# A change to a kernel

A Trainium2 kernel in raw Bass. Each change is traced through the code before it is run; then its result is given, and at the end why.

## The inputs

The reference program's inputs, by name, type and shape:

~~~text
x: float32 [8, 64, 256]
ctx_1024: float32 [8, 1024, 256]
mask_BxSxS2_ik1: int32 [8, 64, 1024]
L0_xattn_w_q: float32 [256, 256]
L0_xattn_w_k: float32 [256, 256]
L0_xattn_w_v: float32 [256, 256]
L0_xattn_w_o: float32 [256, 256]
L0_xattn_b_q: float32 [256]
L0_xattn_b_k: float32 [256]
L0_xattn_b_v: float32 [256]
L0_xattn_b_o: float32 [256]
L0_attn_log_dt: float32 [256, 1]
L0_attn_inv_w_real: float32 [256, 16]
L0_attn_w_imaginary: float32 [256, 16]
L0_attn_B: float32 [256, 16, 2]
L0_attn_P: float32 [1, 256, 16, 2]
L0_attn_C: float32 [256, 16, 2]
L0_attn_D: float32 [256]
L0_ffn_keys: float32 [16, 256]
L0_ffn_w1: float32 [16, 1024, 256]
L0_ffn_b1: float32 [16, 1024]
L0_ffn_w2: float32 [16, 256, 1024]
L0_ffn_b2: float32 [16, 256]
L0_ffn_rw: float32 [16, 256]
L0_ffn_rb: float32 [16]
L1_xattn_gamma: float32 [256]
L1_xattn_beta: float32 [256]
L1_attn_W_in: float32 [1024, 256]
L1_attn_W_out: float32 [256, 512]
L1_attn_W_sB: float32 [16, 512]
L1_attn_W_sC: float32 [16, 512]
L1_attn_W_sD1: float32 [128, 512]
L1_attn_W_sD2: float32 [512, 128]
L1_attn_conv_w: float32 [512, 1, 4]
L1_attn_conv_b: float32 [512]
L1_attn_A_param: float32 [512, 16]
L1_attn_D_param: float32 [512]
L1_ffn_gate_w: float32 [8, 256]
L1_ffn_wg: float32 [8, 128, 256]
L1_ffn_wu: float32 [8, 128, 256]
L1_ffn_wd: float32 [8, 256, 128]
L1_ffn_sg: float32 [128, 256]
L1_ffn_su: float32 [128, 256]
L1_ffn_sd: float32 [256, 128]
~~~

## The kernel

This version passes the check below. Parts that the changes do not touch are left out, as marked.

~~~python
from contextlib import ExitStack
import concourse.bass as bass
import numpy as np
from concourse import mybir
F32 = mybir.dt.float32
F32R = mybir.dt.float32r
I32 = mybir.dt.int32
ACT = mybir.ActivationFunctionType
ALU = mybir.AluOpType
AX = mybir.AxisListType
P = 128
B, S, D = 8, 64, 256
KEYS = 1024
# ... lines 14 to 17 left out
HEADS, DH = 16, 16
HPC = HEADS // DC
PAIRS, PAIR_W = HPC // 2, 2 * DH
EPS = 1e-5
NSTATE, MODES = 16, 5
# ... lines 23 to 31 left out
UNITS = FC
GS = 2
# ... lines 34 to 37 left out
KEYS_AT, VALUES_AT, NEXT_KEYS_AT = (0, 2), (1, 3, 4, 6), (5, 7)
G_BANKS, EARLY_B, EARLY_C = (3, 4, 5, 0), 4, 3
X_BANKS, X1_BANKS = (6, 7), (4, 5)
STACKS = D // 64
STAGE_AT, PHASE_AT, PLAN_END = 51 * 1024, 83 * 1024, 207 * 1024
def columns(widths):
    at, out = 0, {}
# ... lines 45 to 48 left out
FIRST, FIRST_W = columns([("wq", DC * 2 * D), ("bq", STACKS), ("wk", DC * D), ("bk", DC), ("wv", DC * D)])
TABLE, TABLE_W = columns([
    ("ident", P), ("quad", 4), ("pick", PAIR_W), ("before0", E0 * E0),
    ("before1", ROUTED1 * ROUTED1), ("ar", MODES), ("ai", MODES), ("cr", MODES), ("ci", MODES),
    ("alpha", B * MODES), ("beta", B * MODES), ("ones", P), ("minus_half", TC), ("minus_one", DC * MODES)])
LATER, LATER_W = columns([
# ... lines 55 to 59 left out
ROWS, ROWS_W = columns([("bv", D), ("bo", D), ("gamma", D), ("beta", D), ("rb", E0)])
# ... lines 61 to 65 left out
        self.eng, self.sem, self.count = eng, sem, 0
# ... lines 67 to 79 left out
def build(nc, d, out):
    ctx = ExitStack()
    with ctx:
        names = set()
        def sem(name):
            assert name not in names
            names.add(name)
            return ctx.enter_context(nc.semaphore(name))
# ... lines 88 to 99 left out
        rows = sb("common", "rows", [P, ROWS_W])
        b2 = sb("common", "b2", [E0, D])
        X = sb("common", "X", [P, TC, D])
# ... lines 103 to 124 left out
        k_stack = sb("phase", "k_stack", [P, STACKS, KEYS], F32R)
        V = sb("phase", "V", [P, KC, D])
        probs = [sb("phase", f"probs{k}", [P, KEYS]) for k in range(2)]
        probsT = [sb("phase", f"probsT{k}", [P, KC, PAIRS, P]) for k in range(DC)]
        q_part = [sb("phase", f"q_{n}", [P, STACKS, TOK], F32R) for n in ("hi", "lo")]
        q_stack = [sb("phase", f"q_stack_{n}", [P, STACKS, 4, S], F32R) for n in ("hi", "lo")]
        negmax_raw = [sb("phase", f"negmax_raw{k}", [P, 1]) for k in range(2)]
        negmax = [sb("phase", f"negmax{k}", [P, 1]) for k in range(2)]
        sums = [sb("phase", f"sums{k}", [P, PAIRS]) for k in range(DC)]
        inv_sums = [sb("phase", f"inv_sums{k}", [P, PAIRS]) for k in range(DC)]
        inv_diag = sb("phase", "inv_diag", [P, PAIRS, P])
# ... lines 136 to 196 left out
        f_lo = [sb("phase", f"f_lo{k}", [P, 3 * D], F32R) for k in range(FB)]
        x1_hi = sb("phase", "x1_hi", [P, DC, TOK], F32R)
        x1_lo = sb("phase", "x1_lo", [P, DC, TOK], F32R)
        act_f = [sb("phase", f"act_f{k}", [P, TOK]) for k in range(FB)]
        hid_f = [sb("phase", f"hid_f{k}", [P, TOK]) for k in range(FB)]
        hid_hi = [sb("phase", f"hid_hi{k}", [P, TOK], F32R) for k in range(FB)]
        hid_lo = [sb("phase", f"hid_lo{k}", [P, TOK], F32R) for k in range(FB)]
        logits1 = sb("phase", "logits1", [P, TC, ROUTED1])
        above1 = sb("phase", "above1", [P, TC, ROUTED1, ROUTED1])
        tied1 = sb("phase", "tied1", [P, TC, ROUTED1, ROUTED1])
        rank1 = sb("phase", "rank1", [P, TC, ROUTED1])
        best1 = sb("phase", "best1", [P, TC])
        gate1 = sb("phase", "gate1", [P, TC, E1])
        banks = ctx.enter_context(nc.psum_tensor("banks", [P, 8, 512], F32))
        def pb(i):
            return banks[:, i, :] if isinstance(i, int) else banks[:, bass.ds(i, 1), :].rearrange("p a n -> p (a n)")
        def two(i):
            return banks[:, 2 * i:2 * i + 2, :].rearrange("p a n -> p (a n)")
        loaded = {n: sem("loaded_" + n) for n in ("x", "first", "table", "later", "rows", "b2")}
        ctx_loaded = sem("ctx_loaded")
        raw_loaded = [sem(f"raw_loaded{k}") for k in range(2)]
        stored = sem("stored")
        dve_step, pool_step, act_step = sem("dve_step"), sem("pool_step"), sem("act_step")
        stats_ready, moments_ready, var_ready, rstd_ready, xn_ready = (
            sem(n) for n in ("stats_ready", "moments_ready", "var_ready", "rstd_ready", "xn_ready"))
        pair_var_ready, pair_rstd_ready = sem("pair_var_ready"), sem("pair_rstd_ready")
        xt_done, xt0_ready, xt1_ready = sem("xt_done"), sem("xt0_ready"), sem("xt1_ready")
        q_done, q_hi_ready, q_lo_ready, heads_ready = sem("q_done"), sem("q_hi_ready"), sem("q_lo_ready"), sem("heads_ready")
# ... lines 225 to 230 stand in the diff
        inverted, diag_ready, spread_taken, tile_added = (
            sem(n) for n in ("inverted", "diag_ready", "spread_taken", "tile_added"))
        out_done, x_updated = sem("out_done"), sem("x_updated")
        s4_norm = sem("s4_norm")
        s4_exp, taps_ready = sem("s4_exp"), sem("taps_ready")
        conv_ready, silu_ready, back_done = sem("conv_ready"), sem("silu_ready"), sem("back_done")
        hi_done, lo_done, x_hi_ready, x_lo_ready = sem("hi_done"), sem("lo_done"), sem("x_hi_ready"), sem("x_lo_ready")
        keys_ready, logits_done, ssq_ready = sem("keys_ready"), sem("logits_done"), sem("ssq_ready")
        centred, gate_exp, gate_ready = sem("centred"), sem("gate_exp"), sem("gate_ready")
        gate_turned, gateT_ready, bias_done, bias_added = (sem(n) for n in ("gate_turned", "gateT_ready", "bias_done", "bias_added"))
        up_done, gelu_done, h_hi_ready, h_ready = sem("up_done"), sem("gelu_done"), sem("h_hi_ready"), sem("h_ready")
        down_done, combined = sem("down_done"), sem("combined")
        ctxT2_loaded = [sem(f"ctxT2_loaded{p}") for p in range(TC)]
        ctxN2_loaded = [sem(f"ctxN2_loaded{p}") for p in range(TC)]
        mask_loaded = [sem(f"mask_loaded{p}") for p in range(TC)]
        maskneg_ready, scores2_done, max2_ready, exp2_done = (
            sem(n) for n in ("maskneg_ready", "scores2_done", "max2_ready", "exp2_done"))
        turned2, left2_ready, right2_ready, mixed_done = (sem(n) for n in ("turned2", "left2_ready", "right2_ready", "mixed_done"))
        mixed_taken = sem("mixed_taken")
        expa_ready, pads_ready, ag_done, a_ready, g_ready = (sem(n) for n in ("expa_ready", "pads_ready", "ag_done", "a_ready", "g_ready"))
        conv1_ready, a_silu, bc_done, bc_ready = (sem(n) for n in ("conv1_ready", "a_silu", "bc_done", "bc_ready"))
        low_done, low_ready, step_done, abs_ready, soft_ready, drive_ready = (
            sem(n) for n in ("low_done", "low_ready", "step_done", "abs_ready", "soft_ready", "drive_ready"))
        soft_taken, relu_ready, inject_free, step_taken = (
            sem(n) for n in ("soft_taken", "relu_ready", "inject_free", "step_taken"))
        Bbc_done, Cbc_done = (sem(n) for n in ("Bbc_done", "Cbc_done"))
        Bbc_ready = [sem(f"Bbc{s}_ready") for s in range(GS)]
# ... lines 258 to 272 left out
        def piece_at(b, step, last=False):
            return 8 * b + (3 + step - (last and step > NEXT_KEYS_AT[0]))
        block = ctx.enter_context(nc.Block())
        @block.sync
        def _(sp):
            sp.dma_start(X[:], d["x"].rearrange("(c p) n -> p c n", p=P)).then_inc(loaded["x"], 16)
# ... lines 279 to 281 left out
            sp.dma_start(rows[:], d["rows"]).then_inc(loaded["rows"], 16)
# ... lines 283 to 287 left out
            for k, pieces in enumerate((piece_at(B - 2, VALUES_AT[-1]), 8 * B)):
# ... lines 289 to 320 left out
            sp.dma_start(out.rearrange("(c p) n -> p c n", p=P), X[:]).then_inc(stored, 16)
            sp.wait_ge(stored, 16)
        @block.gpsimd
        def _(pool):
# ... lines 325 to 329 left out
            def split_heads(b):
                for g in range(STACKS):
                    pool.wait_ge(q_lo_ready, g + 1)
                    if not (isinstance(b, int) and b == 0):
                        pool.wait_ge(scores_done, 8 * b + (2 * g - 6))
                    for q, to in zip(q_part, q_stack):
                        last = nc.gpsimd.tensor_tensor(
                            to[:, g], over(q[:, g, bass.ds(b * S, S)], 4, 1).bitcast(F32), over(part(table, TABLE, "quad"), S, 2),
                            ALU.mult)
                    last.then_inc(heads_ready, 1)
            def diagonals(b, c):
                pool.wait_ge(inverted, DC * b + (c + 1))
                if not (isinstance(b, int) and b == 0 and c == 0):
                    pool.wait_ge(quarter_done, 8 * b + (PAIRS * c - 3))
                nc.gpsimd.tensor_tensor(inv_diag[:], over(ident, PAIRS, 1), over(inv_sums[c][:], P, 2), ALU.mult)\
# ... lines 345 to 350 left out
            def filter_taps():
                N, MN = DC * NSTATE, [P, MODES, DC * NSTATE]
                mul, add, sub = ALU.mult, ALU.add, ALU.subtract
# ... lines 354 to 387 left out
                pair = {n: part(later, LATER, n).rearrange("p (n two) -> p n two", two=2) for n in ("B", "C", "P")}
                re = {n: pair[n][:, :, 0] for n in pair}
                im = {n: pair[n][:, :, 1] for n in pair}
# ... lines 391 to 476 left out
            for j, n in enumerate(("wk", "wv")):
# ... lines 478 to 482 left out
            def split_low(e, k):
                for q in range(4):
                    cols = slice(q * QW, (q + 1) * QW)
# ... lines 486 to 529 left out
            order.step(nc.gpsimd.tensor_tensor(key_sq[:], keys3, keys3, ALU.mult))
            nc.gpsimd.tensor_scalar(key_sq[:], key_sq[:], -1.0, 0.0, ALU.mult, ALU.add).then_inc(keys_ready, 1)
# ... lines 532 to 535 left out
            def mask_term(p):
                pool.wait_ge(mask_loaded[p], 16)
                nc.gpsimd.tensor_scalar(mask[p][:].bitcast(F32), mask[p][:], 0, NEG * 16, ALU.is_equal, ALU.mult)\
# ... lines 539 to 559 left out
            def injected(m, first_chunk, last=False):
                for g in range(GROUPS):
# ... lines 562 to 568 left out
                    nc.gpsimd.tensor_tensor(inject[g % 2][:], Bbc[:, GS * g:GS * (g + 1), :],
                                            over(chunk_of(drive, m), GS, 1), ALU.mult).then_inc(inject_ready, 1)
                    if g == GROUPS // 2 and not last:
                        step_end(m + 1)
            def step_end(m):
# ... lines 574 to 578 left out
                nc.gpsimd.tensor_tensor(chunk_of(drive, m), chunk_of(delta, m), chunk_of(aT, m), ALU.mult).then_inc(drive_ready, 1)
# ... lines 580 to 596 left out
        def _(act):
            def transposed(k):
                act.wait_ge(xt_done, 2 * k - 1)
                nc.scalar.activation(xnT[:, 0, :], pb(0), ACT.Copy).then_inc(xt0_ready, 1)
            def token_high(k, in_banks, to, ready, low_ready):
                for c in range(DC):
                    act.wait_ge(xt_done, 2 * k - 1 + c)
                    nc.scalar.activation(to[:, c, :], pb(in_banks[c]), ACT.Copy).then_inc(ready, 1)
                act.wait_ge(low_ready, 1)
                nc.scalar.activation(xnT[:, 0, :], pb(in_banks[0]), ACT.Copy).then_inc(xt0_ready, 1)
            def context_high(b, k):
                act.wait_ge(ctx_loaded, 16 * b + 16)
                for c in range(DC):
                    nc.scalar.activation(ctx_hi[k][:, c, :], ctx_raw[:, c, :], ACT.Copy).then_inc(ctx_hi_ready, 1)
            def key_piece(piece, c, half):
                act.wait_ge(proj_done, piece)
                for g in range(2):
                    at = slice(64 * g, 64 * g + 64)
                    nc.scalar.activation(k_stack[at, DC * c + g, half * 512:(half + 1) * 512], pb(4)[at, :], ACT.Identity,
                                         bias=part(first, FIRST, "bk")[at, c:c + 1]).then_inc(k_hi_ready, 1)
            def batch(b, par, last):
                for i in range(8):
                    if i in KEYS_AT:
                        key_piece(piece_at(b, i), 1, KEYS_AT.index(i))
                    if i in NEXT_KEYS_AT and not last:
                        key_piece(piece_at(b, i), 0, NEXT_KEYS_AT.index(i))
                    if i >= 1:
# ... lines 624 to 636 stand in the diff
                nc.scalar.activation(probsT[c][:, KC // 2:KC, j, :], pb(6).rearrange("p (k n) -> p k n", n=P),
                                     ACT.Copy).then_inc(pt1_ready, 1)
            act.wait_ge(loaded["first"], 16)
            for j, n in enumerate(("wk", "wv")):
                nc.scalar.activation(w_kv[j][0][:], part(first, FIRST, n).rearrange("p (c n) -> p c n", c=DC), ACT.Copy)\
                    .then_inc(w_hi_ready, 1)
            transposed(1)
            context_high(0, 0)
            for g in range(STACKS):
                act.wait_ge(q_done, g + 1)
                nc.scalar.activation(q_part[0][:, g, :], pb(Q_BANKS[g]), ACT.Identity, bias=part(first, FIRST, "bq")[:, g:g + 1])\
                    .then_inc(q_hi_ready, 1)
            for half in range(2):
                key_piece(half + 1, 0, half)
            act.wait_ge(loaded["later"], 16)
            nc.scalar.activation(s4dt[:], part(later, LATER, "log_dt"), ACT.Exp).then_inc(s4_exp, 1)
            nc.scalar.activation(s4["ew"][:], part(later, LATER, "inv_w"), ACT.Exp).then_inc(s4_exp, 1)
            batch(0, 0, False)
            with act.Fori(0, B // 2 - 1) as n:
                for k in range(2):
                    batch(2 * n + (1 + k), 1 - k, False)
            batch(B - 1, 1, True)
            second_half(B - 1, 7)
            def split_high(e, half_e, k, q):
                if q == 0:
                    act.wait_ge(raw_loaded[k], 16 * half_e + 16)
                    if not (isinstance(e, int) and e < 2):
                        act.wait_ge(down_done, UNITS * (e - 1))
                cols = slice(q * QW, (q + 1) * QW)
# ... lines 666 to 673 left out
            def gelu(e, u):
                act.wait_ge(up_done, UNITS * e + (u + 1))
                if not (isinstance(e, int) and e == 0 and u < 2):
                    act.wait_ge(h_hi_ready, UNITS * e + (u - 1))
                    act.wait_ge(h_ready, UNITS * e + (u - 1))
                nc.scalar.activation(h_full[u % 2][:], pb(u % 2), ACT.Gelu,
                                     bias=part(later, LATER, "b1")[:, bass.ds(UNITS * e + u, 1)]).then_inc(gelu_done, 1)
            def pair_of_experts(n, is_first, is_last):
                for k in range(2):
                    e = 2 * n + k
                    for u in range(UNITS):
# ... lines 685 to 687 left out
                        if is_first and k == 0 and u == 0:
                            for t in range(TC):
                                if t:
                                    act.wait_ge(ssq_ready, t)
                                nc.scalar.activation(squares[:], xn[:, t, :], ACT.Square, accum_out=sumsq[:, t:t + 1])\
                                    .then_inc(ssq_ready, 1)
                        if is_first and k == 1 and u == 0:
                            act.wait_ge(centred, 1)
                            nc.scalar.activation(gate[:], logits[:], ACT.Exp).then_inc(gate_exp, 1)
# ... lines 697 to 706 left out
            def weights2(p):
                k = p % 2
                act.wait_ge(max2_ready, p + 1)
                nc.scalar.activation(probs2[k][:], probs2[k][:], ACT.Exp, bias=stat2[:, p, 0:1], scale=1.0 / 16,
                                     accum_out=stat2[:, p, 1:2]).then_inc(exp2_done, 1)
# ... lines 712 to 729 left out
            for m in range(CC):
                act.wait_ge(ag_done, m + 1)
                nc.scalar.activation(hidden[m // 2][:, m % 2, :], pb(2 + m), ACT.Identity, scale=conv_w[:, m, KER - 1:KER],
                                     bias=part(later, LATER, "conv_b")[:, m:m + 1]).then_inc(first_tap, 1)
# ... lines 734 to 739 left out
            nc.scalar.activation(exp_a[:], part(later, LATER, "a_param"), ACT.Exp, scale=-1.0).then_inc(expa_ready, 1)
            act.wait_ge(low_done, 1)
            nc.scalar.activation(lowT[:], pb(7), ACT.Copy).then_inc(low_ready, 1)
            def exp_of_step(m):
                act.wait_ge(abs_ready, m + 1)
                nc.scalar.activation(drive[:, m, :], drive[:, m, :], ACT.Exp, scale=-1.0).then_inc(exp_soft, 1)
            for m in range(CC):
                act.wait_ge(step_done, m + 1)
                nc.scalar.activation(drive[:, m, :], pb(2 + m), ACT.Abs, bias=part(later, LATER, "d_param")[:, m:m + 1])\
# ... lines 749 to 755 left out
            for m in range(CC):
                nc.scalar.activation(drive[:, m, :], drive[:, m, :], ACT.Ln, bias=ones[:, 0:1]).then_inc(soft_ready, 1)
# ... lines 758 to 761 left out
            def decays(m, first_chunk):
                for g in range(GROUPS):
# ... lines 764 to 768 left out
                    for s in range(GS):
                        last = nc.scalar.activation(
                            decay[g % 2][:, s, :].rearrange("p (b s) -> p b s", b=B)[:, :, 1:S],
                            row.rearrange("p (b s) -> p b s", b=B)[:, :, 1:S], ACT.Copy,
                            scale=exp_a[:, bass.ds(NSTATE * m + (GS * g + s), 1)])
# ... lines 774 to 814 left out
            nc.scalar.activation(logits1[:], logits1[:], ACT.Exp).then_inc(gate1_exp, 1)
# ... lines 816 to 822 left out
        def _(dve):
            order = Order(dve, dve_step)
            def norm_stats(k, t):
                nc.vector.bn_stats(stats[:, t, :], X[:, t, :]).then_inc(stats_ready, 1)
# ... lines 827 to 832 left out
            def norm_tile(k, t):
                dve.wait_ge(rstd_ready, norm_of(k, t))
                nc.vector.tensor_scalar(xn[:, t, :], X[:, t, :], moments[:, t, 0:1], rstd[:, t:t + 1],
                                        ALU.subtract, ALU.mult).then_inc(xn_ready, 1)
            def layer_norm(k):
                for i in range(TC + 3):
                    for stage, do in enumerate((norm_stats, norm_moments, norm_variance, norm_tile)):
# ... lines 840 to 856 left out
            dve.wait_ge(loaded["rows"], 16)
            dve.wait_ge(xn_ready, norm_of(1, TC - 1))
            nc.vector.tensor_tensor(X[:], X[:], over(part(rows, ROWS, "bo"), TC, 1), ALU.add).then_inc(tile_added, 1)
            bq, bk, bv = part(first, FIRST, "bq"), part(first, FIRST, "bk"), part(rows, ROWS, "bv")
            dve.wait_ge(loaded["first"], 16)
            for g in range(STACKS):
# ... lines 863 to 865 left out
            def key_piece(k_piece, c, half):
                cols = slice(half * 512, (half + 1) * 512)
                for g in range(2):
                    at, to = slice(64 * g, 64 * g + 64), slice(64 - 64 * g, 128 - 64 * g)
                    dve.wait_ge(k_hi_ready, 2 * k_piece + (g - 1))
                    last = nc.vector.scalar_tensor_tensor(
                        k_stack[to, DC * c + g, cols], pb(4)[at, :], bk[at, c:c + 1],
                        k_stack[at, DC * c + g, cols].bitcast(F32), ALU.add, ALU.subtract)
                last.then_inc(piece_taken, 1)
            def value_piece(piece, b, v):
                dve.wait_ge(proj_done, piece)
                if not (isinstance(b, int) and b == 0):
                    dve.wait_ge(quarter_done, 8 * b + (v - 3))
                nc.vector.tensor_tensor(V[:, 2 * v:2 * v + 2, :], pb(4).rearrange("p (k n) -> p k n", k=2), over(bv, 2, 1), ALU.add)\
                    .then_inc(piece_taken, 1)
            def invert_sums(b, c):
                dve.wait_ge(exp_done, 8 * b + PAIRS * (c + 1))
                if not (isinstance(b, int) and b == 0):
                    dve.wait_ge(diag_ready, DC * (b - 1) + (c + 1))
                nc.vector.reciprocal(inv_sums[c][:], sums[c][:]).then_inc(inverted, 1)
            def first_half(b, i):
                c, j = divmod(i, PAIRS)
                dve.wait_ge(t_done, 16 * b + 2 * i + 1)
                nc.vector.tensor_copy(probsT[c][:, 0:KC // 2, j, :], pb(5).rearrange("p (k n) -> p k n", n=P))\
                    .then_inc(pt0_ready, 1)
            def gather(b, par, c):
                dve.wait_ge(quarter_done, 8 * b + PAIRS * (c + 1))
                if not (isinstance(b, int) and b == 0 and c == 0):
                    dve.wait_ge(attn_ready, 2 * b + c)
                nc.vector.tensor_copy(own[:], pb(7)[:, P:2 * P].rearrange("p (h s) -> p h s", h=2)).then_inc(spread_taken, 1)
                dve.wait_ge(spread_taken, 2 * b + (c + 1))
                nc.vector.tensor_tensor(own[:], pb(7)[:, 0:P].rearrange("p (h s) -> p h s", h=2), own[:], ALU.mult)\
                    .then_inc(masked_ready, 1)
                dve.wait_ge(masked_ready, 2 * b + (c + 1))
                nc.vector.tensor_reduce(attn[:, c, par * S:(par + 1) * S], own[:].rearrange("p h s -> p s h"),
                                        AX.X, ALU.add).then_inc(attn_ready, 1)
            def add_tile(n):
                dve.wait_ge(out_done, n + 1)
# ... lines 904 to 909 stand in the diff
                    if i in KEYS_AT:
                        key_piece(4 * b + 3 + KEYS_AT.index(i), 1, KEYS_AT.index(i))
                    elif i in VALUES_AT[1:]:
                        value_piece(piece_at(b, i, last), b, VALUES_AT.index(i))
                    elif i in NEXT_KEYS_AT and not last:
                        key_piece(4 * b + 5 + NEXT_KEYS_AT.index(i), 0, NEXT_KEYS_AT.index(i))
                    if i == 5 and tile is not None:
                        add_tile(tile)
                    if i == 4:
# ... lines 919 to 930 stand in the diff
                        gather(b - 1, 1 - par, 0)
                    if i == 4 and later_one:
                        gather(b - 1, 1 - par, 1)
                    if i >= 1:
                        first_half(b, i - 1)
                    elif later_one:
                        first_half(b - 1, 7)
                    if last and 1 <= i < TC:
                        dve.wait_ge(tile_added, i + 1)
                        norm_begin(2, i - 1)
                    if last and 5 <= i < TC + 4:
                        norm_tile(2, i - 5)
            for half in range(2):
                key_piece(half + 1, 0, half)
            batch(0, 0, False)
            dve.wait_ge(s4_norm, 1)
            nc.vector.reciprocal(s4g[2][:], s4g[2][:]).then_inc(s4_norm, 1)
            with dve.Fori(0, B // 2 - 1) as n:
                batch(2 * n + 1, 1, False)
                batch(2 * n + 2, 0, False, n)
            batch(B - 1, 1, True)
            invert_sums(B - 1, 1)
            gather(B - 1, 1, 0)
            first_half(B - 1, 7)
            gather(B - 1, 1, 1)
            add_tile(TC - 1)
            dve.wait_ge(tile_added, TC + 1)
            dve.sem_inc(x_updated, 1)
# ... lines 959 to 965 left out
            for c in range(DC):
                order.step(nc.vector.tensor_scalar(conv[0][:, c, :], xnT[:, c, :], taps[:, 0, c:c + 1], None, ALU.mult))
                for l in range(1, B):
                    later_cols = conv[0][:, c, l * S:TOK]
                    ins = nc.vector.scalar_tensor_tensor(later_cols, xnT[:, c, 0:TOK - l * S], taps[:, l, c:c + 1],
                                                         later_cols, ALU.mult, ALU.add)
# ... lines 972 to 975 left out
            for h in range(2):
                dve.wait_ge(back_done, h + 1)
                last = nc.vector.tensor_tensor(X[:, 2 * h:2 * h + 2, :], X[:, 2 * h:2 * h + 2, :],
                                               pb(2 + h).rearrange("p (t n) -> p t n", t=2), ALU.add)
            last.then_inc(x_updated, 1)
            def top(values, n, before, count, greater, equal, place_of):
# ... lines 982 to 988 left out
                order.step(nc.vector.tensor_tensor(flat, flat, lower, ALU.mult))
# ... lines 990 to 992 left out
                order.step(nc.vector.tensor_reduce(place_of, greater, AX.X, ALU.add))
                order.step(nc.vector.tensor_scalar(place_of, place_of, float(count), None, ALU.is_lt))
            def router():
# ... lines 996 to 998 left out
                order.step(nc.vector.tensor_tensor(rb, pb(2)[:, TC * E0:(TC + 1) * E0], part(rows, ROWS, "rb"), ALU.add))
# ... lines 1000 to 1004 left out
                order.step(nc.vector.tensor_reduce(best[:], logits[:], AX.X, ALU.max))
                nc.vector.tensor_tensor(logits[:], logits[:], over(best[:], E0, 2), ALU.subtract).then_inc(centred, 1)
                yield
            def router_end():
                dve.wait_ge(gate_exp, 1)
                order.step(nc.vector.tensor_tensor(gate[:], gate[:], rank[:], ALU.mult))
                order.step(nc.vector.tensor_reduce(best[:], gate[:], AX.X, ALU.add))
                order.step(nc.vector.reciprocal(best[:], best[:]))
                nc.vector.tensor_tensor(gate[:], gate[:], over(best[:], E0, 2), ALU.mult).then_inc(gate_ready, 1)
                dve.wait_ge(gate_ready, 1)
            def split_hidden(e, u):
                dve.wait_ge(gelu_done, UNITS * e + (u + 1))
                if not (isinstance(e, int) and e == 0 and u < 4):
# ... lines 1018 to 1022 left out
            def combine(e, k, is_first):
# ... lines 1024 to 1026 left out
                for t in range(TC):
                    y = pb(4 + 2 * k + t // 2)[:, (t % 2) * D:(t % 2 + 1) * D]
                    last = nc.vector.scalar_tensor_tensor(X[:, t, :], y, gate[:, t, bass.ds(e, 1)], X[:, t, :],
                                                          ALU.mult, ALU.add)
                last.then_inc(combined, 1)
            def pair_of_experts(n, is_first):
                for k in range(2):
                    e = 2 * n + k
                    for u in range(UNITS):
# ... lines 1036 to 1042 left out
                        if is_first and k == 1 and u == 7:
                            dve.wait_ge(bias_done, 1)
                            dve.wait_ge(combined, 1)
                            order.step(nc.vector.tensor_tensor(
                                X[:], X[:], banks[:, 2:4, :].rearrange("p a (t n) -> p (a t) n", n=D), ALU.add))
# ... lines 1048 to 1060 left out
            def greatest(p):
# ... lines 1062 to 1066 left out
                order.step(nc.vector.tensor_tensor(probs2[k][:], two(k), mask[p][:].bitcast(F32), ALU.add))
                order.step(nc.vector.tensor_reduce(stat2[:, p, 0:1], probs2[k][:], AX.X, ALU.max))
                nc.vector.tensor_scalar(stat2[:, p, 0:1], stat2[:, p, 0:1], -1.0 / 16, None, ALU.mult).then_inc(max2_ready, 1)
# ... lines 1070 to 1074 left out
            def normalise(p):
# ... lines 1076 to 1079 left out
                nc.vector.tensor_scalar(mixed, pb(6)[:, 0:D], stat2[:, p, 1:2], None, ALU.mult).then_inc(mixed_taken, 1)
# ... lines 1081 to 1085 left out
                order.step(nc.vector.tensor_scalar(mixed, mixed, moments[:, p, 0:1], stat2[:, p, 3:4],
                                                   ALU.subtract, ALU.mult))
                order.step(nc.vector.tensor_tensor(mixed, mixed, part(rows, ROWS, "gamma"), ALU.mult))
                order.step(nc.vector.tensor_tensor(mixed, mixed, part(rows, ROWS, "beta"), ALU.add))
                order.mark(nc.vector.tensor_tensor(X[:, p, :], X[:, p, :], mixed, ALU.add))
# ... lines 1091 to 1109 left out
            for m in range(CC):
# ... lines 1111 to 1113 left out
                for k in range(KER - 1):
                    ins = nc.vector.scalar_tensor_tensor(y, a_pad[:, m, :, k:k + S], conv_w[:, m, k:k + 1], y, ALU.mult, ALU.add)
# ... lines 1116 to 1125 left out
            def first_step_end(m):
# ... lines 1127 to 1131 left out
                nc.vector.tensor_tensor(drive[:, m, :], delta[:, m, :], aT[:, m, :], ALU.mult).then_inc(drive_ready, 1)
# ... lines 1133 to 1147 left out
            def chunk(tile, m):
                return tile[:, m, :] if isinstance(m, int) else tile[:, bass.ds(m, 1), :].rearrange("p c n -> p (c n)")
            def gated(m, last=False):
                dve.wait_ge(y_ready, m + 1)
                if not isinstance(m, int) or m:
                    dve.wait_ge(gated_ready, 2 * m)
                nc.vector.scalar_tensor_tensor(acc[:], chunk(aT, m), d_param[:, bass.ds(m, 1)], pb(m + 2),
                                               ALU.mult, ALU.add).then_inc(gated_ready, 1)
# ... lines 1156 to 1159 left out
                nc.vector.tensor_tensor(gated_sum[:], acc[:], chunk(gT, m), ALU.mult).then_inc(gated_ready, 1)
            def states(m, first_chunk):
                for g in range(GROUPS):
# ... lines 1163 to 1166 left out
                    nc.vector.tensor_tensor_scan(hidden[g % 2][:].rearrange("p g n -> p (g n)"),
                                                 decay[g % 2][:].rearrange("p g n -> p (g n)"),
                                                 inject[g % 2][:].rearrange("p g n -> p (g n)"),
                                                 0.0, ALU.mult, ALU.add).then_inc(scanned, 1)
# ... lines 1171 to 1176 left out
                    nc.vector.tensor_tensor(shown[g % 2][:], hidden[g % 2][:], Cbc[:, GS * g:GS * (g + 1), :], ALU.mult)\
# ... lines 1178 to 1187 left out
            for h in range(2):
                dve.wait_ge(out1_done, h + 1)
                last = nc.vector.tensor_copy(X[:, 2 * h:2 * h + 2, :], pb(6 + h).rearrange("p (t n) -> p t n", t=2))
# ... lines 1191 to 1195 left out
            def centre_logits():
                dve.wait_ge(logits1_done, 1)
                raw_logits = pb(6)[:, 0:TC * ROUTED1].rearrange("p (t e) -> p t e", t=TC)
                order.step(nc.vector.tensor_reduce(best1[:], raw_logits, AX.X, ALU.max))
                nc.vector.tensor_tensor(logits1[:], raw_logits, over(best1[:], ROUTED1, 2), ALU.subtract).then_inc(centred1, 1)
                nc.vector.memset(gate1[:], 1.0).then_inc(gate1_ready, 1)
            def route():
                dve.wait_ge(gate1_exp, 1)
                order.step(nc.vector.tensor_reduce(best1[:], logits1[:], AX.X, ALU.add))
                order.step(nc.vector.reciprocal(best1[:], best1[:]))
                order.step(nc.vector.tensor_tensor(logits1[:], logits1[:], over(best1[:], ROUTED1, 2), ALU.mult))
                yield from top(logits1[:], ROUTED1, "before1", TOP1, above1[:], tied1[:], rank1[:])
                dve.wait_ge(gate1_ready, 1)
                nc.vector.tensor_tensor(gate1[:, :, 0:ROUTED1], logits1[:], rank1[:], ALU.mult).then_inc(gate1_ready, 1)
                dve.wait_ge(gate1_ready, 2)
            def hidden1(n, k):
                dve.wait_ge(silu1_ready, FB * n + (k + 1))
                dve.wait_ge(down1_done, FB * n + (k + 1))
                nc.vector.tensor_tensor(hid_f[k][:], act_f[k][:], pb(2 * k + 1), ALU.mult).then_inc(hid_ready, 1)
# ... lines 1215 to 1219 left out
            def combine1(n, k):
                dve.wait_ge(down1_done, FB * n + (FB + k + 1))
                dve.wait_ge(combined1, FB * n + (k + 1))
                for t in range(TC):
                    y = pb(6 + t // 2)[:, (t % 2) * D:(t % 2 + 1) * D]
                    last = nc.vector.scalar_tensor_tensor(X[:, t, :], y, gate1[:, t, bass.ds(FB * n + k, 1)], X[:, t, :],
                                                          ALU.mult, ALU.add)
# ... lines 1227 to 1253 left out
        def _(pe):
            def mm(o, lhsT, rhs, start, stop):
                return nc.tensor.matmul(o, lhsT, rhs, start=start, stop=stop)
            def weights(tile, layout, name, parts):
                return part(tile, layout, name).rearrange("p (c n) -> p c n", c=parts)
            def transpose_tokens(k, tiles=range(TC), in_banks=(0, 1)):
                for t in tiles:
                    pe.wait_ge(xn_ready, norm_of(k, t))
                    for c in range(DC):
                        done = nc.tensor.transpose(pb(in_banks[c])[:, t * P:(t + 1) * P], xn[:, t, c * P:(c + 1) * P], ident)
                        if t == TC - 1:
                            done.then_inc(xt_done, 1)
# ... lines 1266 to 1271 left out
            for g in range(STACKS):
                for i in range(DC):
                    last = mm(pb(Q_BANKS[g]), wq[:, i, g * P:(g + 1) * P], xnT[:, i, :], i == 0, i == DC - 1)
                last.then_inc(q_done, 1)
            def three(o, a, b):
                passes = [(a[x][i], b[y][i]) for i in range(DC) for x, y in ((0, 0), (0, 1), (1, 0))]
                for n, (x, y) in enumerate(passes):
                    last = mm(o, x, y, n == 0, n == len(passes) - 1)
                return last
            def project_keys(piece, b, par, c, half):
                pe.wait_ge(ctx_lo_ready, DC * b + DC)
                if not (isinstance(piece, int) and piece == 1):
                    pe.wait_ge(piece_taken, piece - 1)
                w = [[w_kv[0][x][:, i, c * P:(c + 1) * P] for i in range(DC)] for x in range(2)]
                ctx = [[of[par][:, i, half * 512:(half + 1) * 512] for i in range(DC)] for of in (ctx_hi, ctx_lo)]
                three(pb(4), w, ctx).then_inc(proj_done, 1)
            def project_values(piece, b, par, v):
                pe.wait_ge(piece_taken, piece - 1)
# ... lines 1290 to 1294 left out
            def turn(b, i):
                pe.wait_ge(exp_done, 8 * b + (i + 1))
                for half in range(2):
                    if not (isinstance(b, int) and b == 0 and i == 0):
                        pe.wait_ge(pt1_ready if half else pt0_ready, 8 * b + i)
                    for k in range(KC // 2):
                        kc = half * (KC // 2) + k
                        last = nc.tensor.transpose(pb(5 + half)[:, k * P:(k + 1) * P],
                                                   probs[i % 2][:, kc * P:(kc + 1) * P], ident)
                    last.then_inc(t_done, 1)
            def weigh(b, c, q):
                pe.wait_ge(piece_taken, piece_at(b, VALUES_AT[q], isinstance(b, int) and b == B - 1))
                if q == 0:
                    pe.wait_ge(pt0_ready, 8 * b + PAIRS * (c + 1))
                    pe.wait_ge(pt1_ready, 8 * b + PAIRS * (c + 1))
                    pe.wait_ge(diag_ready, DC * b + (c + 1))
                    if not (isinstance(b, int) and b == 0 and c == 0):
                        pe.wait_ge(masked_ready, DC * b + c)
                    for j in range(PAIRS):
                        mm(pb(7)[PAIR_W * j:PAIR_W * (j + 1), P:2 * P], part(table, TABLE, "pick"), inv_diag[:, j, :], True, True)
                for kc in (2 * q, 2 * q + 1):
                    for j in range(PAIRS):
                        at = c * P + PAIR_W * j
                        last = mm(pb(7)[PAIR_W * j:PAIR_W * (j + 1), 0:P], V[:, kc, at:at + PAIR_W],
                                  probsT[c][:, kc, j, :], kc == 0, kc == KC - 1)
                last.then_inc(quarter_done, 1)
            def project_out(n):
                pe.wait_ge(attn_ready, 4 * n + 4)
                wo = weights(later, LATER, "wo", DC)
# ... lines 1324 to 1329 stand in the diff
                    g = i // 2
                    piece = piece_at(b, i, last)
                    if i in KEYS_AT:
                        project_keys(piece, b, par, 1, KEYS_AT.index(i))
                    elif i in VALUES_AT:
# ... lines 1335 to 1349 stand in the diff
                        weigh(b - 1, 0, 3)
                    elif 1 <= i < 5 and later_one:
                        weigh(b - 1, 1, i - 1)
                    elif i >= 5:
                        weigh(b, 0, i - 5)
                    if i >= 1:
                        turn(b, i - 1)
                    elif later_one:
                        turn(b - 1, 7)
                    if i == 5 and tile is not None:
                        pe.wait_ge(tile_added, tile + 2)
                        weigh(b, 0, 0)
            pe.wait_ge(w_lo_ready, 2)
            pe.wait_ge(loaded["later"], 16)
            for half in range(2):
                project_keys(half + 1, 0, 0, 0, half)
            batch(0, 0, False)
            with pe.Fori(0, B // 2 - 1) as n:
                batch(2 * n + 1, 1, False)
                batch(2 * n + 2, 0, False, n)
            batch(B - 1, 1, True)
            weigh(B - 1, 0, 3)
            turn(B - 1, 7)
            for q in range(4):
                weigh(B - 1, 1, q)
            transpose_tokens(2, range(TC - 1))
            project_out(TC - 1)
            transpose_tokens(2, [TC - 1])
# ... lines 1378 to 1386 left out
            def up(e, k, u):
                if u == 0:
                    pe.wait_ge(lo_done, 4 * e + 2)
                if not (isinstance(e, int) and e == 0 and u < 2):
                    pe.wait_ge(gelu_done, UNITS * e + (u - 1))
                passes = []
                for c in range(DC):
                    cols = slice(c * F0 + u * P, c * F0 + (u + 1) * P)
                    passes += [(w_hi[k][:, cols], x_hi[:, c, :]), (w_hi[k][:, cols], x_lo[:, c, :]),
                               (w_lo[k][:, cols], x_hi[:, c, :])]
                for i, (w, x) in enumerate(passes):
                    last = mm(pb(u % 2), w, x, i == 0, i == len(passes) - 1)
                last.then_inc(up_done, 1)
            def down(e, k, u):
                pe.wait_ge(h_ready, UNITS * e + (u + 1))
                if u == 0:
                    pe.wait_ge(lo_done, 4 * e + 4)
                    if not (isinstance(e, int) and e < 2):
                        pe.wait_ge(combined, e - 1)
                cols = slice(EW // 2 + u * D, EW // 2 + (u + 1) * D)
                for t in range(TC):
                    tok = slice(t * P, (t + 1) * P)
# ... lines 1409 to 1411 left out
                    for i, (h, w) in enumerate(passes):
                        last = mm(o, h, w, u == 0 and i == 0 and t % 2 == 0, u == UNITS - 1 and i == 2 and t % 2 == 1)
                last.then_inc(down_done, 1)
            def route():
# ... lines 1416 to 1418 left out
                for t in range(TC):
                    for c in range(DC):
                        mm(pb(2)[:, t * E0:(t + 1) * E0], xnT[:, c, t * P:(t + 1) * P], key_sum[:, c, :], c == 0, c == DC - 1)
                for c in range(DC):
                    last = mm(pb(2)[:, TC * E0:(TC + 1) * E0], ones, key_sq[:, c, :], c == 0, c == DC - 1)
                last.then_inc(logits_done, 1)
            def pair_of_experts(n, is_first, is_last):
                for k in range(2):
                    e = 2 * n + k
                    for u in range(UNITS):
# ... lines 1429 to 1440 left out
                        if is_first and k == 1 and u == 5:
                            pe.wait_ge(gateT_ready, 1)
                            pe.wait_ge(loaded["b2"], 16)
                            for t in range(TC):
                                last = mm(pb(2 + t // 2)[:, (t % 2) * D:(t % 2 + 1) * D], gateT[:, t, :], b2[:], True, True)
# ... lines 1446 to 1455 left out
            def score2(p):
# ... lines 1457 to 1460 left out
                for half in range(2):
                    for c in range(DC):
                        for b in range(2):
                            last = mm(pb(2 * k + half)[64 * b:64 * b + 64, :], xnT[:, c, p * P + S * b:p * P + S * (b + 1)],
                                      ctxT2[p][:, b, c, half * 512:(half + 1) * 512], c == 0, c == DC - 1)
                last.then_inc(scores2_done, 1)
            def turn2(p):
                pe.wait_ge(exp2_done, p + 1)
                for half in range(2):
                    if p:
                        pe.wait_ge(right2_ready if half else left2_ready, p)
                    for j in range(KC // 2):
                        kc = half * (KC // 2) + j
                        last = nc.tensor.transpose(pb(4 + half)[:, j * P:(j + 1) * P], probs2[p % 2][:, kc * P:(kc + 1) * P], ident)
                    last.then_inc(turned2, 1)
            def mix2(p):
# ... lines 1477 to 1481 left out
                for kc in range(KC):
                    for b in range(2):
                        last = mm(pb(6)[64 * b:64 * b + 64, 0:D], probsT2[:, kc, S * b:S * (b + 1)], ctxN2[p][:, b, kc, :],
# ... lines 1485 to 1499 left out
            def project_in(o, m):
                for c in range(DC):
                    last = mm(o, w_in[:, c, m * P:(m + 1) * P], xnT[:, c, :], c == 0, c == DC - 1)
# ... lines 1503 to 1506 left out
            def project_low(m):
                pe.wait_ge(a_silu, m + 1)
                return mm(pb(7), w_sd1[:, m, :], aT[:, m, :], m == 0, m == CC - 1)
            def project_bc(m):
                return mm(pb(6)[0:2 * NSTATE, :], w_sbc[:, m, :], aT[:, m, :], m == 0, m == CC - 1)
# ... lines 1512 to 1520 left out
            for m in range(CC):
                pe.wait_ge(a_ready, m + 1)
                mm(pb(2 + m), w_sd2[:, m * P:(m + 1) * P], lowT[:], True, True).then_inc(step_done, 1)
# ... lines 1524 to 1534 left out
            def broadcast(row, o):
                return mm(o, two_hot[:, row:row + 1].broadcast_to([4 * NSTATE, P]), bc[:], True, True)
# ... lines 1537 to 1546 left out
            def sum_states(m, g):
                pe.wait_ge(shown_ready, GROUPS * m + (g + 1))
                for s in range(GS):
                    last = mm(pb(m + 2), ident, shown[g % 2][:, s, :], g == 0 and s == 0, g == GROUPS - 1 and s == GS - 1)
# ... lines 1551 to 1555 left out
            def project_out1(m, last):
                pe.wait_ge(gated_ready, 2 * m + 2)
                for t in range(TC):
                    done = mm(pb(6 + t // 2)[:, (t % 2) * D:(t % 2 + 1) * D], gated_sum[:, t * P:(t + 1) * P],
                              w_out[:, bass.ds(m * D, D)], False, last and t % 2 == 1)
                    if last and t % 2:
                        done.then_inc(out1_done, 1)
                if not last:
                    done.then_inc(projected, 1)
# ... lines 1565 to 1578 left out
            for t in range(TC):
                last = mm(pb(6 + t // 2)[:, (t % 2) * D:(t % 2 + 1) * D], ident, X[:, t, :], t % 2 == 0, False)
# ... lines 1581 to 1595 left out
            def down1(n, k):
                pe.wait_ge(hid_lo_ready, FB * n + (k + 1))
                pe.wait_ge(combined1, FB * n + (k + 1))
                for t in range(TC):
                    tok = slice(t * P, (t + 1) * P)
                    hi, lo, w_hi_, w_lo_ = hid_hi[k][:, tok], hid_lo[k][:, tok], f_hi[k][:, 2 * D:3 * D], f_lo[k][:, 2 * D:3 * D]
                    for i, (h, w) in enumerate(((hi, w_hi_), (hi, w_lo_), (lo, w_hi_))):
                        last = mm(pb(6 + t // 2)[:, (t % 2) * D:(t % 2 + 1) * D], h, w, i == 0, i == 2)
# ... lines 1604 to 1617 left out
            for t in range(TC):
                for c in range(DC):
                    last = mm(pb(6)[:, t * ROUTED1:(t + 1) * ROUTED1], xnT[:, c, t * P:(t + 1) * P], gate_w[:, c, :],
# ... lines 1621 to 1625 left out
def _tables():
# ... lines 1627 to 1632 left out
    pick = p[None, :PAIR_W] // DH == p[:, None] // S
# ... lines 1634 to 1653 left out
def _layouts(x, ctx_1024, mask_BxSxS2_ik1, **w):
# ... lines 1655 to 1667 left out
    out["first"] = side(FIRST, {
        "wq": weight("L0_xattn_w_q").reshape(P, DC, STACKS, 1, 64).repeat(2, axis=3), "wk": weight("L0_xattn_w_k"), "wv": weight("L0_xattn_w_v"),
        "bq": g["L0_xattn_b_q"].reshape(STACKS, 1, 64).repeat(2, axis=1).reshape(STACKS, P).T, "bk": rows_in(g["L0_xattn_b_k"])})
# ... lines 1671 to 1682 left out
    row = np.concatenate([g["L0_xattn_b_v"], g["L0_xattn_b_o"], g["L1_xattn_gamma"], g["L1_xattn_beta"], g["L0_ffn_rb"]])
    out["rows"] = np.ascontiguousarray(np.broadcast_to(row, (P, ROWS_W)))
# ... lines 1685 to 1705 left out
~~~

## The check

Each version is built for the chip and then run in the instruction-level simulator with its race detector on. The run must end, and the outputs must be finite and agree with the reference within bounds. A version can fail by a data race, a semaphore race, a deadlock, NaN or inf, wrong values, a read of memory that it has not written, or a refusal by the build. The simulator fills memory that was never written with NaN and refuses most reads of bytes that still belong to an earlier tile.

## Change 1, to the kernel above

~~~diff
--- before.py
+++ after.py
@@ -225,6 +225,7 @@
         w_hi_ready, w_lo_ready, ctx_hi_ready, ctx_lo_ready = (
             sem(n) for n in ("w_hi_ready", "w_lo_ready", "ctx_hi_ready", "ctx_lo_ready"))
         proj_done, k_hi_ready, piece_taken = sem("proj_done"), sem("k_hi_ready"), sem("piece_taken")
+        half_scores = sem("half_scores")
         scores_done, raw_max, max_ready, exp_done = sem("scores_done"), sem("raw_max"), sem("max_ready"), sem("exp_done")
         t_done, pt0_ready, pt1_ready = sem("t_done"), sem("pt0_ready"), sem("pt1_ready")
         quarter_done, masked_ready, attn_ready = sem("quarter_done"), sem("masked_ready"), sem("attn_ready")
@@ -624,13 +625,17 @@
                         second_half(b, i - 1)
                     elif not (isinstance(b, int) and b == 0):
                         second_half(b - 1, 7)
-                    act.wait_ge(max_ready, 8 * b + (i + 1))
-                    if i >= 2 or not (isinstance(b, int) and b == 0):
-                        act.wait_ge(t_done, 16 * b + 2 * (i - 1))
-                    nc.scalar.activation(probs[i % 2][:], two(i % 2), ACT.Exp, bias=negmax[i % 2][:], scale=0.25,
-                                         accum_out=sums[i // PAIRS][:, i % PAIRS:i % PAIRS + 1]).then_inc(exp_done, 1)
+                    if i % 2 == 0:
+                        for pair in (i, i + 1):
+                            exponentials(b, pair)
                     if i == 2 and not last:
                         context_high(b + 1, 1 - par)
+            def exponentials(b, i):
+                act.wait_ge(max_ready, 8 * b + (i + 1))
+                if i >= 2 or not (isinstance(b, int) and b == 0):
+                    act.wait_ge(t_done, 16 * b + 2 * (i - 1))
+                nc.scalar.activation(probs[i % 2][:], two(i % 2), ACT.Exp, bias=negmax[i % 2][:], scale=0.25,
+                                     accum_out=sums[i // PAIRS][:, i % PAIRS:i % PAIRS + 1]).then_inc(exp_done, 1)
             def second_half(b, i):
                 c, j = divmod(i, PAIRS)
                 act.wait_ge(t_done, 16 * b + 2 * i + 2)
@@ -904,6 +909,13 @@
                 dve.wait_ge(tile_added, n + 1)
                 to = X[:, n, :] if isinstance(n, int) else X[:, bass.ds(n, 1), :].rearrange("p t n -> p (t n)")
                 nc.vector.tensor_tensor(to, to, pb(7)[:, 256:512], ALU.add).then_inc(tile_added, 1)
+            def greatest_score(b, i):
+                dve.wait_ge(scores_done, 8 * b + (i + 1))
+                nc.vector.tensor_reduce(negmax_raw[i % 2][:], two(i % 2),
+                                        AX.X, ALU.max, negate=True).then_inc(raw_max, 1)
+                dve.wait_ge(raw_max, 8 * b + (i + 1))
+                nc.vector.tensor_scalar(negmax[i % 2][:], negmax_raw[i % 2][:], 0.25, None, ALU.mult)\
+                    .then_inc(max_ready, 1)
             def batch(b, par, last, tile=None):
                 later_one = not (isinstance(b, int) and b == 0)
                 for i in range(8):
@@ -919,12 +931,9 @@
                         invert_sums(b, 0)
                     if i == 0 and later_one:
                         invert_sums(b - 1, 1)
-                    dve.wait_ge(scores_done, 8 * b + (i + 1))
-                    nc.vector.tensor_reduce(negmax_raw[i % 2][:], two(i % 2),
-                                            AX.X, ALU.max, negate=True).then_inc(raw_max, 1)
-                    dve.wait_ge(raw_max, 8 * b + (i + 1))
-                    nc.vector.tensor_scalar(negmax[i % 2][:], negmax_raw[i % 2][:], 0.25, None, ALU.mult)\
-                        .then_inc(max_ready, 1)
+                    if i % 2 == 0:
+                        for pair in (i, i + 1):
+                            greatest_score(b, pair)
                     if i == VALUES_AT[0]:
                         value_piece(piece_at(b, i), b, 0)
                     if i == 0 and later_one:
@@ -1324,6 +1333,23 @@
                 for c in range(DC):
                     last = mm(pb(7)[:, 256:512], attn[:, c, :], wo[:, c, :], c == 0, c == DC - 1)
                 last.then_inc(out_done, 1)
+            def score_stack(b, g):
+                pe.wait_ge(heads_ready, STACKS * b + (g + 1))
+                pe.wait_ge(piece_taken, 8 * b + 2 if g < 2 else piece_at(b, KEYS_AT[1]))
+                if g or not (isinstance(b, int) and b == 0):
+                    pe.wait_ge(exp_done, 8 * b + 2 * g)
+                for swap in range(2):
+                    for n, q in enumerate(q_stack):
+                        for pair in range(2):
+                            for half in range(2):
+                                rows = slice(64 * (half ^ swap) + PAIR_W * pair, 64 * (half ^ swap) + PAIR_W * (pair + 1))
+                                done = mm(pb(2 * pair + half), q[rows, g, 2 * pair:2 * pair + 2, :],
+                                          k_stack[rows, g, half * 512:(half + 1) * 512], swap == n == 0, swap == n == 1)
+                            if swap == n == 1:
+                                done.then_inc(scores_done, 1)
+                    if not swap:
+                        done.then_inc(half_scores, 1)
+                        pe.wait_ge(half_scores, STACKS * b + (g + 1))
             def batch(b, par, last, tile=None):
                 later_one = not (isinstance(b, int) and b == 0)
                 for i in range(8):
@@ -1335,15 +1361,8 @@
                         project_values(piece, b, par, VALUES_AT.index(i))
                     elif not last:
                         project_keys(piece, b + 1, 1 - par, 0, NEXT_KEYS_AT.index(i))
-                    pe.wait_ge(heads_ready, STACKS * b + (g + 1))
-                    pe.wait_ge(piece_taken, 8 * b + 2 if g < 2 else piece_at(b, KEYS_AT[1]))
-                    if later_one or i >= 2:
-                        pe.wait_ge(exp_done, 8 * b + (i - 1))
-                    for half in range(2):
-                        for n, q in enumerate(q_stack):
-                            done = mm(pb(2 * (i % 2) + half), q[:, g, 2 * (i % 2):2 * (i % 2) + 2, :],
-                                      k_stack[:, g, half * 512:(half + 1) * 512], n == 0, n == 1)
-                    done.then_inc(scores_done, 1)
+                    if i % 2 == 0:
+                        score_stack(b, g)
                     if i == 5 and tile is not None:
                         project_out(tile)
                     elif i == 0 and later_one:
~~~

### Trace

1. Hunks in order.
   - A semaphore `half_scores` is added.
   - ACT: the exp moves into `exponentials(b, i)`. Two run at each even `i`, over `probs[i % 2]`, `two(i % 2)` (banks 0/1 or 2/3), `negmax` and `sums`.
   - DVE: the maximum moves into `greatest_score(b, i)`, and two run at each even `i`.
   - PE: `score_stack(b, g)` is added. It uses 32-row operands, banks 0 to 3, two `swap` passes, `scores_done` twice and `half_scores` once.
   - PE `batch`: the per-pair matmuls and their three waits give way to `score_stack` at even `i`.

2. Does the narrower contraction drop terms? The old operand took all 128 rows with `2 * (i % 2)` choosing two of four heads.
   - `q_stack` is q times `quad`, whose values are left out.
   - `wq` is laid out as 64 columns repeated twice, so row p of stack g holds dimension 64g + p%64. `weigh` pairs index i with V columns 32i to 32i+31.
   - For that pairing to be correct in the old code, pair 0 must be nonzero only in rows 0-31 and 64-95, and pair 1 only in 32-63 and 96-127.
   - New rows: pair 0, half 0 has swap 0 → 0-31, swap 1 → 64-95. Half 1 has 64-95, then 0-31. Pair 1 has 32-63 and 96-127 in both orders.
   - Each bank therefore receives both k_hi and k_lo row blocks, for q hi and q lo. Only zero products are skipped.

3. Flags: `swap == n == 0` chains to swap 0 and n 0, so start is set on the first of four matmuls per bank. `swap == n == 1` sets stop on the fourth. Each output covers 128 partitions by 512 fp32, exactly one bank, so a start clears only its own bank. Interleaving four banks does not disturb bits. The weights are [32, 2, 64], 128 columns, and the moving operand is [32, 512]. Starts at 0/32/64/96 are row positions the Trainium skill's tensor-engine page permits.

4. Can two row tiles write one bank at once? The Trainium skill's PSUM page warns that different row tiles in one bank collide.
   - In swap 0, bank 0 uses rows 0-31, bank 1 rows 64-95, bank 2 rows 32-63, bank 3 rows 96-127. n=0 and n=1 keep the same tile per bank.
   - Swap 1 changes bank 0 to 64-95 and bank 1 to 0-31, so a wait is needed there.
   - The last swap 0 matmul carries `half_scores`, then `pe.wait_ge(half_scores, STACKS * b + (g + 1))`. With STACKS=4: b=0,g=0 waits 1; b=3,g=2 waits 15; b=7,g=3 waits 32. One increment per stack gives exactly those counts.
   - The tensor-engine page says matmuls complete in program order even when tiled, so the last one's increment covers all eight. Closed by that wait.

5. Next stack: swap 0 of g+1 changes bank 0's tile back. `exp_done` ≥ 8b+2g stands before it. For b=0,g=1 that is 2: exps 0 and 1 finished, each behind `max_ready`, behind `scores_done`. All four banks are written and read. For b=1,g=0 it is 8, exp(0,7).
   At b=0,g=0 there is no exp wait. `piece_taken` ≥ 2 comes from DVE `key_piece` calls queued after DVE's q low loop and, through `k_hi_ready`, after ACT's `q_hi_ready` loop. The earlier bank contents are consumed.

6. `scores_done`: the increment sits in the pair loop under swap 1, n 1. Pair 0 increments after its half 1 matmul, with banks 0 and 1 final, then pair 1 for banks 2 and 3. Two per stack, eight per batch. DVE waiting 8b+1 reads banks 0/1 while PE writes only 2/3. ACT then reads 0/1 while DVE reads 2/3, so no bank is shared.
   Pool's `split_heads` wait of 8b+2g-6 is the second increment of stack g in batch b-1, after all reads of `q_stack[:, g]`.

7. Reuse of `negmax`: the stack g reduction needs `scores_done`, produced after PE saw both exps of stack g-1. The old reader is finished. `raw_max` ≥ 8b+i+1 still separates the reduction from the scaling.

8. Reuse of `probs`: exp(b,i) waits `t_done` 16b+2(i-1), which is turn i-2. For exp(b,3), issued at i=2, that is 16b+4, turn 1, which PE issues in iteration 2 after `score_stack(1)`. For exp(b,1), b≥1, it is 16b, turn(b-1,7), issued at i=0. The slot is free each time.

9. Does a circular wait appear?
   - PE at i=2 needs exps 0 and 1, queued at ACT i=0 with no further PE work than `score_stack(0)` and, for b≥1, turn(b-1,7) in PE i=0.
   - PE i=0 then runs weigh(b-1,0,3) and turn(b-1,7). That turn needs `exp_done` 8b, and exp(b-1,7) was queued at ACT i=6, waiting for its `max_ready` and for turn(b-1,5), in PE i=6.
   - Middle: PE i=4 needs exp 3, which needs turn 1 in PE i=2. Turn 1 needs `pt0_ready`/`pt1_ready` 8b+1 from the copies of turn 0 at DVE/ACT i=1. These follow PE i=1.
   - DVE i=2 needs `k_hi_ready` from ACT i=2, reached after second_half(0), released by turn 0 in PE i=1. Value piece 0 at i=1 needs quarter 8b-3 from weigh(b-1,1,0) in PE i=1, whose mask and copy inputs come from DVE and ACT i=0. No cycle.
   - Last batch: stack 3 at PE i=6 needs exps 4 and 5, from i=4. The tail's turn(7) needs exp 7, queued at ACT i=6.

10. Sums: `invert_sums(b, 0)` at i=4 waits 8b+4, exps 0 to 3, all queued by i=2. Before exp(b,4) writes `sums[1]`, `invert_sums(b-1,1)` ran on DVE at i=0, ahead of the maxima whose `max_ready` releases the exp. `sums[0]` for batch b+1 is likewise behind the i=4 inversion.

11. `k_stack`: stacks 0/1 are rewritten at i=5 and 7 on ACT, after exps up to 5, so scores of stacks 0/1 are over. Stacks 2/3 are rewritten at i=0 and 2 after exp(b-1,7). Reads of stacks 2/3 wait for 8b+5, the second key piece at i=2. `context_high` at i=2 now follows exp 3 and still precedes its use at PE i=5.

12. Pool's batch ordering is left out. Its printed waits keep their counts: `heads_ready` is still 4b+g+1, and `inverted` depends on exps available as in step 10 and, for b≥1, on `diag_ready`. `exponentials` is defined before the first `batch` call executes. The full semaphore total is not printed; one is added.

13. The riskiest access is the swap 1 write by another row tile into banks 0 to 3, closed by `pe.wait_ge(half_scores, STACKS * b + (g + 1))`. Counts, bank sharing and contraction all hold. The forecast is a pass, with residual doubt over the unprinted Pool order and `quad` table.

Verdict before the run: it passes the check (chance of passing: 85 in 100).

### Result

The version passed the check.

## Why change 1 passed

A near version failed with a data race:

~~~text
PsumBankConflict: PSUM bank conflict (core 0): PE WRITE(banks) and the earlier PE WRITE(banks) both use PSUM bank 0, partitions 0-31, and nothing orders them: the earlier instruction is PE instruction #39 and engine PE is only synchronized with PE instructions through #28. PSUM collision: two Tensor Engine matmuls from different row tiles (stationary operands at SBUF partitions 0 and 64, tiling mode 32x128) write the same PSUM bank quadrant (partitions 0-127 and 0-127) without ordering. The PE array runs different row tiles of one tiling mode concurrently; on trn2 this is NRT error 1004 (PSUM_COLLISION) at 4 or more fp32 columns per matmul and silently wrong sums at 1-2 columns.
[cut]
~~~

From that version to this one:

~~~diff
--- before.py
+++ after.py
@@ -226,4 +226,5 @@
             sem(n) for n in ("w_hi_ready", "w_lo_ready", "ctx_hi_ready", "ctx_lo_ready"))
         proj_done, k_hi_ready, piece_taken = sem("proj_done"), sem("k_hi_ready"), sem("piece_taken")
+        half_scores = sem("half_scores")
         scores_done, raw_max, max_ready, exp_done = sem("scores_done"), sem("raw_max"), sem("max_ready"), sem("exp_done")
         t_done, pt0_ready, pt1_ready = sem("t_done"), sem("pt0_ready"), sem("pt1_ready")
@@ -1347,4 +1348,7 @@
                             if swap == n == 1:
                                 done.then_inc(scores_done, 1)
+                    if not swap:
+                        done.then_inc(half_scores, 1)
+                        pe.wait_ge(half_scores, STACKS * b + (g + 1))
             def batch(b, par, last, tile=None):
                 later_one = not (isinstance(b, int) and b == 0)
~~~

The easiest break is in `score_stack`. `half ^ swap` makes each of banks 0 to 3 take matmuls from two row tiles: bank 0 gets operands at rows 0-31 while `swap` is 0 and at rows 64-95 while it is 1. The old matmul used all 128 rows, so a bank's group never changed row tile.

The Trainium skill's PSUM page says that different row tiles must not write one bank at the same time, and that software must separate them. The near version lacked the `half_scores` lines. Its message names PE writes to bank 0 with stationary operands at partitions 0 and 64, in 32x128 tiling, which are the two tiles bank 0 gets within one stack. The message does not print the stack.

Here the last of the eight `swap` 0 matmuls increments `half_scores`, and PE waits for `STACKS * b + (g + 1)`: 1 for the first stack, 32 for the last. The skill's tensor-engine page says matmuls complete in program order, so that one increment covers all eight. Within a `swap` pass each bank keeps one tile. The change back at the next stack stands behind `exp_done` at `8 * b + 2 * g`, after every read of the four banks.

On a chip. No chip run of this version is shown, and a pass in the simulator leaves that open.

The trace in hindsight. The forecast was right. Step 4 decided it: it found the change of row tile inside a bank, asked whether the two tiles can write together, and closed that with the `half_scores` wait and its counts 1, 15 and 32. Step 5 closed the same hazard between stacks. Step 2 inferred the zero rows from the old pairing, since the values of `quad` are left out; the agreement with the reference supports that inference in the simulator. Step 12 left open Pool's batch order and the semaphore total; the completed build and run settle both for this version. Step 5's remark on the banks' earlier contents rests partly on left-out lines, `Q_BANKS` among them.

To carry over. When a full-row matmul group is cut into row tiles of one tiling mode that accumulate into one PSUM bank, list the stationary start rows each bank receives, and require a completion wait or an explicit drain wherever that row tile changes, even between two matmuls on the same PE queue.
